# A change to a kernel

A Trainium2 kernel in Tile for eight cores. Each change is traced through the code before it is run; then its result is given, and at the end why.

## The inputs

From the reference program:

~~~python
kernel_name = 'mk_adaln_d1_jaxref_r4_60af2d'
~~~

The reference program's inputs, by name, type and shape, before any split over the cores:

~~~text
L0_attn_x: bfloat16 [4, 2048, 256]
L0_attn_Wq: bfloat16 [256, 256]
L0_attn_Wk: bfloat16 [256, 256]
L0_attn_Wv: bfloat16 [256, 256]
L0_attn_Wo: bfloat16 [256, 256]
L0_attn_bo: bfloat16 [256]
L0_attn_proj: bfloat16 [16, 64, 16]
L0_ffn_router_prob: bfloat16 [4, 512, 4]
L0_ffn_norm_w: bfloat16 [256]
L0_ffn_norm_b: bfloat16 [256]
L0_ffn_q_w: bfloat16 [256, 256]
L0_ffn_q_b: bfloat16 [256]
L0_ffn_k_w: bfloat16 [256, 256]
L0_ffn_k_b: bfloat16 [256]
L0_ffn_v_w: bfloat16 [256, 256]
L0_ffn_v_b: bfloat16 [256]
L0_ffn_o_w: bfloat16 [256, 256]
L0_ffn_o_b: bfloat16 [256]
L0_c: bfloat16 [4, 256]
L0_wmod: bfloat16 [256, 1536]
~~~

## The kernel

This version passes the check below.

~~~python
import numpy as np
import ml_dtypes
import concourse.bass as bass
from concourse import mybir
from concourse.libnrt import (
    TRN2_NUM_CORES_PER_NODE,
    PhysicalAddress,
    get_dma_mask_from_physical,
    logical_to_physical_core_id,
)
BF = mybir.dt.bfloat16
F32 = mybir.dt.float32
ALU = mybir.AluOpType
ACTF = mybir.ActivationFunctionType
AX = mybir.AxisListType
ET = mybir.EngineType
GAMMA = 0.7
EPS_F = 1e-6
EPS_LN = 1e-5
QBLOCKS = [(0, 512), (512, 256), (768, 256)]
def input_shard_spec():
    return {
        "L0_attn_x": (("core_a", "core_b"), "hbm", None),
        "L0_c": (("core_a", "core_b"), None),
    }
def _const_bf16():
    ident = np.eye(128, dtype=np.float32)
    ind = np.zeros((128, 1024), np.float32)
    for h in range(16):
        ind[h, h * 64:(h + 1) * 64] = -1.0
        ind[16 + h, h * 64:(h + 1) * 64] = -1.0
    ind8 = np.zeros((128, 8), np.float32)
    for h in range(8):
        ind8[h * 16:(h + 1) * 16, h] = 0.5
    m2 = np.zeros((128, 34), np.float32)
    m2[0:64, 0:16] = 1.0
    m2[64:128, 16:32] = 1.0
    m2[0:64, 32] = 1.0
    m2[64:128, 33] = 1.0
    return np.concatenate([ident, ind, ind8, m2], axis=1).astype(ml_dtypes.bfloat16)
def _const_f32():
    p = np.arange(128)
    out = np.zeros((8, 128, 15 + 512), np.float32)
    within = np.where(p < 32, p, np.where((p >= 64) & (p < 96), p - 32, 10000))
    main = (within < 64)
    for r in range(8):
        for seg in range(2):
            m = 256 >> (2 * (r % 2) + seg)
            for c in range(2):
                out[r, :, seg * 2 + c] = (c * 128 + p) < m
            for pair in range(4):
                out[r, :, 4 + seg * 4 + pair] = (pair * 64 + within) < m
            out[r, :, 15 + seg * 256:15 + (seg + 1) * 256] = (np.arange(256) < m)[None, :]
        out[r, :, 12] = main
        out[r, :, 13] = np.where(main, -3.0e38, 0.0)
        out[r, :, 14] = np.where(main, GAMMA, -2.0 * GAMMA)
    return out
def _phys(rank_logical, node_id_4):
    return logical_to_physical_core_id(rank_logical, node_id_4, trn_type="TRN2")
def _engines(src, dst, count):
    free = get_dma_mask_from_physical(src, dst)
    mine = [e for e in range(16) if free >> e & 1][:count]
    return sum(1 << e for e in mine), len(mine)
def kernel(tc, ins, outs):
    nc = tc.nc
    out = outs[0]
    node = TRN2_NUM_CORES_PER_NODE
    cb_t = nc.inline_tensor(_const_bf16(), name="cst_b")
    cf_t = nc.inline_tensor(_const_f32(), name="cst_f")
    IN = {k.replace("L0_", ""): v for k, v in ins.items()}
    NB = len(QBLOCKS)
    with (
        tc.sbuf_pool(name="sb", bufs=1) as sb,
        tc.sbuf_pool(name="wk", bufs=2) as wk,
        tc.psum_pool(name="ps", bufs=2) as ps,
    ):
        KVloc = sb.tile([128, 8, 33], F32, name="KVloc")
        KVrem = sb.tile([128, 8, 33], F32, name="KVrem")
        KL = [sb.tile([128, 4, 512], BF, name=f"KL{g}") for g in range(2)]
        KR = [sb.tile([128, 4, 512], BF, name=f"KR{g}") for g in range(2)]
        VL = [sb.tile([128, 4, 8, 64], BF, name=f"VL{g}") for g in range(2)]
        VR = [sb.tile([128, 4, 8, 64], BF, name=f"VR{g}") for g in range(2)]
        OUTS = [sb.tile([128, n // 128, 256], BF, name=f"OUT{j}") for j, (_, n) in enumerate(QBLOCKS)]
        OREC = [nc.dram_tensor(f"orec{j}", [8, n // 128, 128, 256], BF) for j, (_, n) in enumerate(QBLOCKS)]
        coll = tc.collective(
            replica_groups=[list(range(8))],
            shared_outs=[KVrem[:]] + [t[:] for t in KR + VR + OREC],
            sems=3 + NB,
        )
        with coll as cc:
            s_kv, s_g0, s_g1 = cc.sems[:3]
            s_out = cc.sems[3:]
            def big(name="big"):
                return ps.tile([128, 1024], F32, tag="big", name=name)
            def mm(name="mm"):
                return ps.tile([128, 512], F32, tag="mm", name=name)
            def mmb(name="mmb"):
                return ps.tile([128, 512], BF, tag="mm", name=name)
            def acc(name="acc"):
                return ps.tile([128, 512], F32, tag="acc", name=name)
            nc.scalar.preload_act_table_set("natural_log_exp_and_others")
            X = sb.tile([128, 8, 256], BF, name="X")
            xv = IN["attn_x"][0].rearrange("(t p) d -> p t d", p=128)
            CBI = sb.tile([128, 128], BF, name="CBI")
            CB = sb.tile([128, 1066], BF, name="CB")
            CF = sb.tile([128, 527], F32, name="CF")
            WN = {}
            def load_w(eng, key):
                t = sb.tile([128, 2, 256], BF, name="wn_" + key)
                eng.dma_start(out=t[:], in_=IN[key].rearrange("(c p) d -> p c d", p=128))
                WN[key] = t
            nc.sync.dma_start(out=X[:, 0:4, :], in_=xv[:, 0:4, :])
            cT = sb.tile([128, 2], BF, name="cT")
            nc.scalar.dma_start(out=cT[:], in_=IN["c"][0].rearrange("(k p) -> p k", p=128))
            nc.scalar.dma_start(out=X[:, 4:8, :], in_=xv[:, 4:8, :])
            nc.sync.dma_start(out=CBI[:], in_=cb_t[:, 0:128])
            load_w(nc.sync, "attn_Wk")
            WM = sb.tile([128, 2, 1536], BF, name="WM")
            wmv = IN["wmod"].rearrange("(k p) n -> p k n", p=128)
            PJ = sb.tile([128, 8, 16], BF, name="PJ")
            nc.scalar.dma_start(
                out=PJ[:],
                in_=IN["attn_proj"].rearrange("h m d -> (h m) d").rearrange("(j p) d -> p j d", p=128),
            )
            nc.sync.dma_start(out=WM[:, :, 0:512], in_=wmv[:, :, 0:512])
            nc.sync.dma_start(out=CB[:], in_=cb_t[:, 128:1194])
            load_w(nc.sync, "attn_Wv")
            load_w(nc.sync, "attn_Wq")
            nc.sync.dma_start(out=WM[:, :, 512:1536], in_=wmv[:, :, 512:1536])
            load_w(nc.sync, "attn_Wo")
            pid = nc.sync.partition_id()
            nc.sync.dma_start(out=CF[:], in_=cf_t[bass.ds(pid, 1), :, :].rearrange("o p f -> (o p) f"))
            BO = sb.tile([128, 256], BF, name="BO")
            OB = sb.tile([128, 256], BF, name="OB")
            nc.sync.dma_start(out=BO[:], in_=IN["attn_bo"][:].unsqueeze(0).to_broadcast([128, 256]))
            NWC = sb.tile([128, 2], BF, name="NWC")
            NBC = sb.tile([128, 2], BF, name="NBC")
            nc.sync.dma_start(out=NWC[:], in_=IN["ffn_norm_w"].rearrange("(k p) -> p k", p=128))
            nc.sync.dma_start(out=NBC[:], in_=IN["ffn_norm_b"].rearrange("(k p) -> p k", p=128))
            for key in ("ffn_k_w", "ffn_q_w", "ffn_v_w", "ffn_o_w"):
                load_w(nc.sync, key)
            nc.sync.dma_start(out=OB[:], in_=IN["ffn_o_b"][:].unsqueeze(0).to_broadcast([128, 256]))
            QBb = sb.tile([128, 4], BF, name="QBb")
            VBb = sb.tile([128, 4], BF, name="VBb")
            nc.gpsimd.memset(VBb[:], 0.0)
            qbv = IN["ffn_q_b"].rearrange("(r a d) -> a d r", a=2, d=32)
            vbv = IN["ffn_v_b"].rearrange("(r a d) -> a d r", a=2, d=32)
            for a in range(2):
                for du in range(2):
                    nc.sync.dma_start(out=QBb[a * 64 + du * 32:a * 64 + du * 32 + 32, :], in_=qbv[a])
                nc.sync.dma_start(out=VBb[a * 64:a * 64 + 32, :], in_=vbv[a])
            ident = CBI[:]
            IND = CB[:, 0:1024]
            IND8 = CB[:, 1024:1032]
            M2 = CB[:, 1032:1066]
            qlim = CF[:, 13:14]
            coef = CF[:, 14:15]
            PJN = sb.tile([128, 2, 4, 128], BF, name="PJN")
            nc.vector.memset(PJN[:], 0.0)
            epsT = sb.tile([128, 1], F32, name="epsT")
            nc.vector.memset(epsT[:], EPS_LN)
            ones_b = sb.tile([128, 128], BF, name="ones_b")
            nc.gpsimd.memset(ones_b[:], 1.0)
            ST = {}
            for nm in ("K", "Q"):
                ST[nm] = sb.tile([128, 1024], BF, name="ST" + nm)
                nc.vector.memset(ST[nm][:], 0.0)
            V1 = sb.tile([128, 8, 8, 33], BF, name="V1")
            nc.gpsimd.memset(V1[:, :, :, 32:33], 1.0)
            PJv = PJ[:].rearrange("p (c j) d -> p c j d", c=2)
            for j in range(4):
                for a in range(2):
                    nc.gpsimd.tensor_copy(
                        out=PJN[a * 64:a * 64 + 64, :, j, (2 * j + a) * 16:(2 * j + a) * 16 + 16],
                        in_=PJv[a * 64:a * 64 + 64, :, j, :],
                    )
            e0 = sb.tile([128, 2], F32, name="e0")
            sil = sb.tile([128, 2], BF, name="sil")
            nc.scalar.activation(e0[:], cT[:], ACTF.Exp, scale=-1.0)
            nc.vector.tensor_scalar(e0[:], e0[:], 1.0, None, ALU.add)
            nc.vector.reciprocal(e0[:], e0[:])
            nc.vector.tensor_tensor(sil[:], cT[:], e0[:], ALU.mult)
            WT = {}
            def wtrans(key):
                tp = mmb("tr_w")
                for ic in range(2):
                    for oc in range(2):
                        nc.tensor.transpose(
                            tp[:, ic * 256 + oc * 128:ic * 256 + (oc + 1) * 128],
                            WN[key][:, oc, ic * 128:(ic + 1) * 128], ident,
                        )
                return tp
            def wplain(key):
                tp = wtrans(key)
                t = sb.tile([128, 2, 256], BF, name="wt_" + key)
                nc.scalar.copy(t[:].rearrange("p a b -> p (a b)"), tp[:])
                WT[key] = t
            st6 = sb.tile([128, 8, 6], F32, name="st6")
            mv = sb.tile([128, 8, 2], F32, name="mv")
            rs = sb.tile([128, 8], F32, name="rs")
            xh = sb.tile([128, 8, 256], BF, name="xh", tag="xh")
            hT = [sb.tile([128, 1024], BF, name=f"hT{c}") for c in range(2)]
            def rstd(dst, var):
                nc.scalar.activation(dst, var, ACTF.Ln, bias=epsT[:])
                nc.scalar.activation(dst, dst, ACTF.Exp, scale=-0.5)
            MC = sb.tile([128, 4], F32, name="MC")
            def mod_cols():
                mc = mm("modc")
                for i in range(4):
                    for k in range(2):
                        nc.tensor.matmul(
                            mc[:, i:i + 1], WM[:, k, i * 128:(i + 1) * 128], sil[:, k:k + 1],
                            start=(k == 0), stop=(k == 1),
                        )
                nc.vector.tensor_copy(out=MC[:, 0:2], in_=mc[:, 0:2])
                nc.vector.tensor_scalar(MC[:, 2:4], mc[:, 2:4], 1.0, None, ALU.add)
            def ln1(g):
                for t in range(4 * g, 4 * g + 4):
                    nc.vector.bn_stats(st6[:, t, :], X[:, t, :])
                    nc.vector.bn_aggr(mv[:, t, :], st6[:, t, :])
                rstd(rs[:, 4 * g:4 * g + 4], mv[:, 4 * g:4 * g + 4, 1])
                for t in range(4 * g, 4 * g + 4):
                    nc.vector.tensor_scalar(
                        xh[:, t, :], X[:, t, :], mv[:, t, 0:1], rs[:, t:t + 1], ALU.subtract, ALU.mult
                    )
                if g == 0:
                    mod_cols()
                for c in range(2):
                    tp = mmb("tr_h")
                    for i in range(4):
                        nc.tensor.transpose(
                            tp[:, i * 128:(i + 1) * 128], xh[:, 4 * g + i, c * 128:(c + 1) * 128], ident
                        )
                    nc.scalar.activation(
                        hT[c][:, g * 512:(g + 1) * 512], tp[:], ACTF.Identity,
                        bias=MC[:, c:c + 1], scale=MC[:, 2 + c:3 + c],
                    )
            wplain("attn_Wk")
            ln1(0)
            ln1(1)
            PD = [sb.tile([128, 512], BF, name=f"PD{c}") for c in range(2)]
            for c in range(2):
                tp = mmb("tr_p")
                for j in range(4):
                    nc.tensor.transpose(tp[:, j * 128:(j + 1) * 128], PJN[:, c, j, :], ident)
                nc.scalar.copy(PD[c][:], tp[:])
            MX = {n: sb.tile([128, 8, 16], F32, name="MX" + n) for n in "KQ"}
            FT = {n: [sb.tile([128, 1024], BF, name=f"FT{n}{c}") for c in range(2)] for n in "KQ"}
            SQ = {n: [sb.tile([128, 1024], BF, name=f"SQ{n}{c}", tag=f"SQ{c}") for c in range(2)] for n in "KQ"}
            def proj_T(n, g):
                w = WT["attn_W" + n.lower()]
                sl = slice(g * 512, (g + 1) * 512)
                for c in range(2):
                    p = acc("pT") if n == "K" else mm("pT")
                    for ic in range(2):
                        nc.tensor.matmul(
                            p[:], w[:, ic, c * 128:(c + 1) * 128], hT[ic][:, sl],
                            start=(ic == 0), stop=(ic == 1),
                        )
                    nc.scalar.activation(FT[n][c][:, sl], p[:], ACTF.Copy, scale=0.25)
                    sq = nc.gpsimd if n == "K" else nc.vector
                    sq.tensor_tensor(SQ[n][c][:, sl], FT[n][c][:, sl], FT[n][c][:, sl], ALU.mult)
            def pass1(n, g):
                for i in range(4):
                    t = 4 * g + i
                    b = big("xw1")
                    for c in range(2):
                        nc.tensor.matmul(
                            b[:, c * 512:(c + 1) * 512], FT[n][c][:, t * 128:(t + 1) * 128], PD[c][:],
                            start=True, stop=True,
                        )
                    nc.vector.tensor_reduce(
                        MX[n][:, t, :], b[:].rearrange("p (h m) -> p h m", m=64), AX.X, ALU.max
                    )
                nn = mm("nn")
                for i in range(4):
                    t = 4 * g + i
                    for c in range(2):
                        nc.tensor.matmul(
                            nn[:, i * 16 + c * 8:i * 16 + c * 8 + 8],
                            SQ[n][c][:, t * 128:(t + 1) * 128], IND8, start=True, stop=True,
                        )
                sh = wk.tile([128, 4, 16], F32, name="sh")
                shb = wk.tile([128, 4, 32], BF, name="shb")
                nc.vector.tensor_tensor(
                    sh[:], MX[n][:, 4 * g:4 * g + 4, :],
                    nn[:, 0:64].rearrange("p (t h) -> p t h", h=16), ALU.add,
                )
                nc.vector.tensor_copy(out=shb[:, :, 0:16], in_=sh[:])
                nc.vector.tensor_tensor(shb[:, :, 16:32], sh[:], shb[:, :, 0:16], ALU.subtract)
                tp = mmb("tr_s")
                for i in range(4):
                    nc.tensor.transpose(tp[0:32, i * 128:(i + 1) * 128], shb[:, i, :], ident)
                nc.vector.tensor_copy(out=ST[n][0:32, g * 512:(g + 1) * 512], in_=tp[0:32, :])
            def vproj(t):
                p = mm("vp")
                for ic in range(2):
                    nc.tensor.matmul(
                        p[:, 0:256], hT[ic][:, t * 128:(t + 1) * 128], WT["attn_Wv"][:, ic, :],
                        start=(ic == 0), stop=(ic == 1),
                    )
                nc.scalar.copy(V1[:, t, :, 0:32], p[:, 0:256].rearrange("p (r d) -> p r d", d=32))
            def pass2K(t):
                b = big("xw2")
                for c in range(2):
                    nc.tensor.matmul(
                        b[:, c * 512:(c + 1) * 512], FT["K"][c][:, t * 128:(t + 1) * 128], PD[c][:],
                        start=True, stop=False,
                    )
                    nc.tensor.matmul(
                        b[:, c * 512:(c + 1) * 512], ST["K"][:, t * 128:(t + 1) * 128],
                        IND[:, c * 512:(c + 1) * 512], start=False, stop=True,
                    )
                ek = wk.tile([128, 1024], BF, name="ek")
                nc.scalar.activation(ek[:], b[:], ACTF.Exp)
                for p in range(8):
                    nc.tensor.matmul(
                        kvacc[:, p * 33:p * 33 + 33], ek[:, p * 128:(p + 1) * 128], V1[:, t, p, :],
                        start=(t == 0 and p == 0), stop=(t == 7 and p == 7), skip_group_check=True,
                    )
            proj_T("K", 0)
            pass1("K", 0)
            proj_T("K", 1)
            wplain("attn_Wv")
            wplain("attn_Wq")
            for t in range(4):
                vproj(t)
            pass1("K", 1)
            for t in range(4, 8):
                vproj(t)
            for g in range(2):
                nc.gpsimd.memset(VL[g][:, :, :, 32:64], 1.0)
            silb = sb.tile([128, 2, 128], BF, name="silb")
            for k in range(2):
                nc.vector.tensor_copy(out=silb[:, k, :], in_=sil[:, k:k + 1].to_broadcast([128, 128]))
            MR = sb.tile([128, 4, 256], F32, name="MR")
            for s in range(2):
                mr = mm("modr")
                for k in range(2):
                    nc.tensor.matmul(
                        mr[:], silb[:, k, :], WM[:, k, 512 + s * 512:1024 + s * 512],
                        start=(k == 0), stop=(k == 1),
                    )
                nc.scalar.copy(MR[:, 2 * s:2 * s + 2, :].rearrange("p a b -> p (a b)"), mr[:])
            SBr = MR[:, 1, :]
            CB1 = sb.tile([128, 256], F32, name="CB1")
            nc.vector.tensor_scalar(CB1[:], MR[:, 2, :], 1.0, None, ALU.add)
            def clamp(i, name, eng):
                dst = sb.tile([128, 256], F32, name=name)
                sg = wk.tile([128, 256], F32, name="sg")
                ab = wk.tile([128, 256], F32, name="ab")
                eng.tensor_scalar(sg[:], MR[:, i, :], 0.0, 2.0, ALU.is_ge, ALU.mult)
                eng.tensor_scalar(sg[:], sg[:], -1.0, None, ALU.add)
                eng.tensor_tensor(ab[:], sg[:], MR[:, i, :], ALU.mult)
                eng.tensor_scalar(ab[:], ab[:], 0.25, None, ALU.max)
                eng.tensor_tensor(dst[:], sg[:], ab[:], ALU.mult)
                return dst
            GA = clamp(0, "GA", nc.vector)
            WOG = sb.tile([128, 2, 256], BF, name="WOG")
            tp = wtrans("attn_Wo")
            for ic in range(2):
                nc.vector.tensor_tensor(WOG[:, ic, :], tp[:, ic * 256:(ic + 1) * 256], GA[:], ALU.mult)
            BOG = sb.tile([128, 256], F32, name="BOG")
            nc.gpsimd.tensor_tensor(BOG[:], BO[:], GA[:], ALU.mult)
            X1 = sb.tile([128, 8, 256], F32, name="X1")
            for t in range(8):
                nc.gpsimd.tensor_tensor(X1[:, t, :], X[:, t, :], BOG[:], ALU.add)
            NWM = sb.tile([128, 4], F32, name="NWM")
            NBM = sb.tile([128, 4], F32, name="NBM")
            nwf = sb.tile([128, 2], F32, name="nwf")
            nc.vector.tensor_copy(out=nwf[:], in_=NWC[:])
            for s in range(2):
                nc.vector.tensor_tensor(NWM[:, 2 * s:2 * s + 2], NWC[:], CF[:, 2 * s:2 * s + 2], ALU.mult)
                nc.vector.tensor_tensor(NBM[:, 2 * s:2 * s + 2], NBC[:], CF[:, 2 * s:2 * s + 2], ALU.mult)
            QB = sb.tile([128, 4], F32, name="QB")
            nc.vector.tensor_copy(out=QB[:], in_=QBb[:])
            WD = {}
            for key in ("ffn_k_w", "ffn_q_w"):
                tp = wtrans(key)
                t = sb.tile([128, 2, 512], BF, name="wd_" + key)
                tv = t[:].rearrange("p c (a u d) -> p (c a) u d", u=2, d=32)
                src = tp[:].rearrange("p (a d) -> p a d", d=32)
                nc.scalar.copy(tv[:, :, 0, :], src)
                nc.vector.tensor_copy(out=tv[:, :, 1, :], in_=src)
                WD[key] = t
            wplain("ffn_v_w")
            KW2 = sb.tile([128, 2, 512], BF, name="KW2", tag="kw2")
            for ic in range(2):
                nc.scalar.activation(
                    KW2[:, ic, :], WD["ffn_k_w"][:, ic, :], ACTF.Square, scale=nwf[:, ic:ic + 1]
                )
            sgp = mm("sig")
            for p in range(4):
                for ic in range(2):
                    nc.tensor.matmul(
                        sgp[:, p:p + 1], KW2[:, ic, p * 128:(p + 1) * 128], ones_b[:, 0:1],
                        start=(ic == 0), stop=(ic == 1),
                    )
            KBI = sb.tile([128, 4], F32, name="KBI")
            nc.vector.tensor_scalar(KBI[:], sgp[:, 0:4], 1e-30, None, ALU.add)
            nc.scalar.activation(KBI[:], KBI[:], ACTF.Ln)
            nc.scalar.activation(KBI[:], KBI[:], ACTF.Exp, scale=0.5)
            nc.vector.tensor_scalar(KBI[:], KBI[:], coef, None, ALU.mult)
            nc.vector.memset(WD["ffn_k_w"][:].rearrange("p c (a u d) -> p (c a) u d", u=2, d=32)[:, :, 1, :], 0.0)
            kvacc = acc("kvacc")
            for t in range(8):
                pass2K(t)
            vs = acc("vs")
            for t in range(8):
                nc.tensor.matmul(
                    vs[:, 0:264], ones_b[:], V1[:, t, :, :].rearrange("p a b -> p (a b)"),
                    start=(t == 0), stop=(t == 7),
                )
            kvf = KVloc[:].rearrange("p a b -> p (a b)")
            nc.vector.tensor_scalar(kvf, vs[:, 0:264], EPS_F, None, ALU.mult)
            nc.vector.tensor_tensor(kvf, kvf, kvacc[:, 0:264], ALU.add)
            NE = 16
            def pair_send(transfers, sem):
                for arm in tc.SwitchCoreId([ET.Pool], n=4 * node):
                    lg = arm.logical
                    base = lg - lg % 8
                    me = arm.pa.phys
                    dst = _phys(base + ((lg % 8) ^ 1), arm.node_id_4)
                    mask, cnt = _engines(me, dst, NE)
                    assert cnt == NE, cnt
                    pa = PhysicalAddress.from_phys(dst)
                    for o, i in transfers:
                        cc.remote_dma(o, i, remote_sem=sem, pid=pa.pnc, routing_id=pa.rid, dma_engine_mask=mask)
            pair_send([(KVrem[:], KVloc[:])], s_kv)
            cc.wait_inc(s_kv, NE, acquire=[KVrem[:]])
            EQ = sb.tile([128, 8, 1024], BF, name="EQ")
            def pass2Q(g):
                sl = slice(g * 512, (g + 1) * 512)
                for p2 in range(4):
                    b = big("xwq")
                    for i in range(2):
                        p = 2 * p2 + i
                        c = p // 4
                        nc.tensor.matmul(
                            b[:, i * 512:(i + 1) * 512], PD[c][:, (p % 4) * 128:(p % 4 + 1) * 128],
                            FT["Q"][c][:, sl], start=True, stop=False,
                        )
                        nc.tensor.matmul(
                            b[:, i * 512:(i + 1) * 512], IND[:, p * 128:(p + 1) * 128],
                            ST["Q"][:, sl], start=False, stop=True,
                        )
                    nc.scalar.activation(
                        EQ[:, 2 * p2:2 * p2 + 2, sl], b[:].rearrange("p (a b) -> p a b", a=2), ACTF.Exp
                    )
            proj_T("Q", 0)
            pass1("Q", 0)
            pass2Q(0)
            KVB = sb.tile([128, 8, 34], BF, name="KVB")
            KVE = sb.tile([128, 8, 34], BF, name="KVE")
            nc.vector.tensor_tensor(KVloc[:], KVloc[:], KVrem[:], ALU.add)
            nc.vector.tensor_tensor(
                KVB[:, :, 0:32], KVloc[:, :, 0:32], M2[:, 0:32].unsqueeze(1).to_broadcast([128, 8, 32]), ALU.mult
            )
            nc.vector.tensor_tensor(
                KVB[:, :, 32:34], KVloc[:, :, 32:33].to_broadcast([128, 8, 2]),
                M2[:, 32:34].unsqueeze(1).to_broadcast([128, 8, 2]), ALU.mult,
            )
            nc.vector.tensor_scalar(
                KVE[:].rearrange("p a b -> p (a b)"), KVB[:].rearrange("p a b -> p (a b)"), EPS_F, None, ALU.mult
            )
            H2 = sb.tile([128, 8, 256], F32, name="H2")
            Y2 = sb.tile([128, 8, 256], BF, name="Y2", tag="xh")
            sa1 = sb.tile([128, 8, 6], F32, name="sa1")
            ma1 = sb.tile([128, 8, 2], F32, name="ma1")
            ra1 = sb.tile([128, 8], F32, name="ra1")
            sa2 = sb.tile([128, 8, 6], F32, name="sa2")
            ma2 = sb.tile([128, 8, 2], F32, name="ma2")
            ra2 = sb.tile([128, 8], F32, name="ra2")
            XN = [[sb.tile([128, 512], BF, name=f"XN{g}{c}") for c in range(2)] for g in range(2)]
            QA = [sb.tile([128, 4, 512], BF, name=f"QA{g}") for g in range(2)]
            def attn1(t):
                a = acc("nd") if t < 4 else mm("nd")
                for p in range(8):
                    nc.tensor.matmul(
                        a[:, p * 34:(p + 1) * 34], EQ[:, p, t * 128:(t + 1) * 128], KVB[:, p, :],
                        start=(p == 0), stop=False, skip_group_check=True,
                    )
                nc.tensor.matmul(
                    a[:, 0:272], ones_b[:], KVE[:].rearrange("p a b -> p (a b)"),
                    start=False, stop=True, skip_group_check=True,
                )
                av = a[:, 0:272].rearrange("p (r f) -> p r f", f=34)
                dn = wk.tile([128, 8, 2], F32, name="dn")
                nc.vector.tensor_scalar(dn[:], av[:, :, 32:34], 64.0 * EPS_F, None, ALU.add)
                nc.vector.reciprocal(dn[:], dn[:])
                at = wk.tile([128, 256], BF, name="at")
                nc.vector.tensor_tensor(
                    at[:].rearrange("p (r a d) -> p r a d", a=2, d=16),
                    av[:, :, 0:32].rearrange("p r (a d) -> p r a d", a=2),
                    dn[:].unsqueeze(3).to_broadcast([128, 8, 2, 16]), ALU.mult,
                )
                tp = mmb("tr_a")
                for c in range(2):
                    nc.tensor.transpose(tp[:, c * 128:(c + 1) * 128], at[:, c * 128:(c + 1) * 128], ident)
                aT = wk.tile([128, 256], BF, name="aT")
                nc.scalar.copy(aT[:], tp[:, 0:256])
                wo = mm("wo")
                for c in range(2):
                    nc.tensor.matmul(
                        wo[:, 0:256], aT[:, c * 128:(c + 1) * 128], WOG[:, c, :], start=(c == 0), stop=(c == 1)
                    )
                nc.vector.tensor_tensor(X1[:, t, :], wo[:, 0:256], X1[:, t, :], ALU.add)
                nc.vector.bn_stats(sa1[:, t, :], X1[:, t, :])
                nc.vector.bn_aggr(ma1[:, t, :], sa1[:, t, :])
                rstd(ra1[:, t:t + 1], ma1[:, t, 1:2])
                nc.vector.scalar_tensor_tensor(
                    H2[:, t, :], X1[:, t, :], ma1[:, t, 0:1], CB1[:], ALU.subtract, ALU.mult
                )
                nc.vector.scalar_tensor_tensor(
                    H2[:, t, :], H2[:, t, :], ra1[:, t:t + 1], SBr, ALU.mult, ALU.add
                )
                nc.vector.bn_stats(sa2[:, t, :], H2[:, t, :])
                nc.vector.bn_aggr(ma2[:, t, :], sa2[:, t, :])
                rstd(ra2[:, t:t + 1], ma2[:, t, 1:2])
                nc.vector.tensor_scalar(
                    Y2[:, t, :], H2[:, t, :], ma2[:, t, 0:1], ra2[:, t:t + 1], ALU.subtract, ALU.mult
                )
            def qkv(g):
                for c in range(2):
                    tp = mmb("tr_y")
                    for i in range(4):
                        nc.tensor.transpose(
                            tp[:, i * 128:(i + 1) * 128], Y2[:, 4 * g + i, c * 128:(c + 1) * 128], ident
                        )
                    if g == 0 and c == 0:
                        nc.scalar.activation(
                            XN[g][c][:], tp[:], ACTF.Identity,
                            bias=NBM[:, 2 * g + c:2 * g + c + 1], scale=NWM[:, 2 * g + c:2 * g + c + 1],
                        )
                    else:
                        nc.vector.tensor_scalar(
                            XN[g][c][:], tp[:], NWM[:, 2 * g + c:2 * g + c + 1],
                            NBM[:, 2 * g + c:2 * g + c + 1], ALU.mult, ALU.add,
                        )
                def kq(p):
                    if g == 0:
                        b = big("qk")
                        m = [b[:, 0:512], b[:, 512:1024]]
                    else:
                        m = [mm("qk1")[:], mm("qk2")[:]]
                    for i, key in enumerate(("ffn_k_w", "ffn_q_w")):
                        for ic in range(2):
                            nc.tensor.matmul(
                                m[i], WD[key][:, ic, p * 128:(p + 1) * 128], XN[g][ic][:],
                                start=(ic == 0), stop=(ic == 1),
                            )
                    if g == 0:
                        nc.scalar.activation(KL[g][:, p, :], m[0], ACTF.Identity, bias=KBI[:, p:p + 1])
                    else:
                        nc.vector.tensor_scalar(KL[g][:, p, :], m[0], KBI[:, p:p + 1], None, ALU.add)
                    nc.vector.tensor_scalar(QA[g][:, p, :], m[1], QB[:, p:p + 1], qlim, ALU.add, ALU.max)
                def vv(i):
                    m = mm("v2")
                    for ic in range(2):
                        nc.tensor.matmul(
                            m[:, 0:256], XN[g][ic][:, i * 128:(i + 1) * 128], WT["ffn_v_w"][:, ic, :],
                            start=(ic == 0), stop=(ic == 1),
                        )
                    src = m[:, 0:256].rearrange("p (h d) -> p h d", d=32)
                    if g == 0:
                        nc.scalar.copy(VL[g][:, i, :, 0:32], src)
                    else:
                        nc.vector.tensor_copy(out=VL[g][:, i, :, 0:32], in_=src)
                for p in range(4):
                    kq(p)
                    vv(p)
                pair_send([(KR[g][:], KL[g][:]), (VR[g][:], VL[g][:])], (s_g0, s_g1)[g])
                cc.wait_inc((s_g0, s_g1)[g], 2 * NE, acquire=[KR[g][:], VR[g][:]])
            for t in range(4):
                attn1(t)
            proj_T("Q", 1)
            pass1("Q", 1)
            pass2Q(1)
            qkv(0)
            for t in range(4, 8):
                attn1(t)
            qkv(1)
            OT = [sb.tile([128, 4, n], BF, name=f"OT{j}") for j, (_, n) in enumerate(QBLOCKS)]
            for j in range(NB):
                nc.vector.memset(OT[j][:], 0.0)
            PART = [sb.tile([128, 512], F32, name=f"PART{p}") for p in range(4)]
            OWS = []
            RC = []
            def out_weights():
                late = sb.tile([128, 1], BF, name="late")
                gate = nc.gpsimd.tensor_copy(out=late[:], in_=QA[1][:, 3, 0:1])
                with tc.issue_after(gate.ins):
                    out_weights_body()
            def out_weights_body():
                GB = clamp(3, "GB", nc.gpsimd)
                GBM = [sb.tile([128, 256], F32, name=f"GBM{s}") for s in range(2)]
                for s in range(2):
                    nc.gpsimd.tensor_tensor(GBM[s][:], GB[:], CF[:, 15 + s * 256:15 + (s + 1) * 256], ALU.mult)
                    OWS.append(sb.tile([128, 4, 256], BF, name=f"OWS{s}"))
                    RC.append(sb.tile([128, 256], F32, name=f"RC{s}"))
                OWN = sb.tile([128, 2, 512], BF, name="OWN", tag="kw2")
                nc.gpsimd.memset(OWN[:], 0.0)
                nc.gpsimd.tensor_copy(
                    out=OWN[:].rearrange("p c (a u d) -> p (c a) u d", u=2, d=32)[:, :, 0, :],
                    in_=WN["ffn_o_w"][:].rearrange("p c (a d) -> p (c a) d", d=32),
                )
                for p2 in range(2):
                    tp = mmb("tr_o")
                    for i in range(2):
                        for oc in range(2):
                            nc.tensor.transpose(
                                tp[:, i * 256 + oc * 128:i * 256 + (oc + 1) * 128],
                                OWN[:, oc, (2 * p2 + i) * 128:(2 * p2 + i + 1) * 128], ident,
                            )
                    for i in range(2):
                        for s in range(2):
                            p = 2 * p2 + i
                            nc.vector.scalar_tensor_tensor(
                                OWS[s][:, p, :], tp[:, i * 256:(i + 1) * 256],
                                CF[:, 4 + s * 4 + p:5 + s * 4 + p], GBM[s][:], ALU.mult, ALU.mult,
                            )
                VBB = sb.tile([128, 4, 128], BF, name="VBB")
                for p in range(4):
                    nc.gpsimd.tensor_copy(out=VBB[:, p, :], in_=VBb[:, p:p + 1].to_broadcast([128, 128]))
                for s in range(2):
                    rp = mm("rc")
                    for p in range(4):
                        nc.tensor.matmul(
                            rp[:, 0:256], VBB[:, p, :], OWS[s][:, p, :], start=(p == 0), stop=(p == 3)
                        )
                    nc.gpsimd.tensor_tensor(RC[s][:], OB[:], GBM[s][:], ALU.mult)
                    nc.vector.tensor_tensor(RC[s][:], RC[s][:], rp[:, 0:256], ALU.add)
                for t in range(8):
                    nc.gpsimd.tensor_tensor(H2[:, t, :], H2[:, t, :], GB[:], ALU.mult)
                    nc.gpsimd.tensor_tensor(X1[:, t, :], X1[:, t, :], H2[:, t, :], ALU.add)
                    nc.gpsimd.tensor_tensor(X1[:, t, :], X1[:, t, :], RC[t // 4][:], ALU.add)
            LOC0 = [(0, 0, i) for i in range(4)]
            REM0 = [(1, 0, i) for i in range(4)]
            LATE = [(0, 1, i) for i in range(4)] + [(1, 1, i) for i in range(4)]
            steps = []
            def add_steps(j, p, kbs, first, last, kind):
                n = QBLOCKS[j][1]
                m = 512 // n
                for i in range(0, len(kbs), m):
                    steps.append(
                        dict(j=j, p=p, kbs=kbs[i:i + m], start=first and i == 0,
                             stop=last and i + m >= len(kbs), kind=kind)
                    )
            for p in (0, 2):
                add_steps(0, p, LOC0, True, False, 0)
                add_steps(0, p + 1, LOC0, True, False, 0)
                add_steps(0, p, REM0, False, True, 0)
                add_steps(0, p + 1, REM0, False, True, 0)
            for p in range(4):
                add_steps(0, p, LATE, True, True, 1)
            for j in range(1, NB):
                for p in range(4):
                    add_steps(j, p, LOC0 + REM0 + LATE, True, True, 2)
            accs = {}
            def emit_qk(st):
                j, p, n = st["j"], st["p"], QBLOCKS[st["j"]][1]
                q0 = QBLOCKS[j][0]
                g, qs = q0 // 512, slice(q0 % 512, q0 % 512 + n)
                b = big("sc")
                for i, (rem, kg, kk) in enumerate(st["kbs"]):
                    Ks = (KL, KR)[rem][kg]
                    for ab in range(2):
                        rows = slice(ab * 64, ab * 64 + 64)
                        nc.tensor.matmul(
                            b[:, ab * 512 + i * n:ab * 512 + (i + 1) * n], Ks[rows, p, kk * 128:(kk + 1) * 128],
                            QA[g][rows, p, qs], start=True, stop=True, skip_group_check=True,
                        )
                st["b"] = b
            def emit_exp(st):
                P = wk.tile([128, 1024], BF, name="P", bufs=3)
                nc.scalar.activation(P[:], st["b"][:], ACTF.Exp, scale=0.0625)
                st["P"] = P
            def emit_pv(st):
                j, p, n = st["j"], st["p"], QBLOCKS[st["j"]][1]
                if st["start"]:
                    accs[p] = acc("pv")
                a = accs[p]
                for i, (rem, kg, kk) in enumerate(st["kbs"]):
                    Vs = (VL, VR)[rem][kg]
                    for ab in range(2):
                        nc.tensor.matmul(
                            a[ab * 64:ab * 64 + 64, 0:n], Vs[:, kk, 2 * p + ab, :],
                            st["P"][:, ab * 512 + i * n:ab * 512 + (i + 1) * n],
                            start=st["start"] and i == 0, stop=st["stop"] and i == len(st["kbs"]) - 1,
                            skip_group_check=True,
                        )
                if not st["stop"]:
                    return
                if st["kind"] == 0:
                    nc.vector.tensor_copy(out=PART[p][:], in_=a[:])
                    return
                if st["kind"] == 1:
                    nc.vector.tensor_tensor(PART[p][:], PART[p][:], a[:], ALU.add)
                    a = PART[p]
                R = wk.tile([128, 512], F32, name="R")
                nc.vector.reciprocal(R[:, 0:n], a[:, 0:n])
                for ab in range(2):
                    o = ab * 64
                    nc.vector.tensor_tensor(
                        OT[j][o:o + 32, p, :], a[o:o + 32, 0:n], R[o + 32:o + 64, 0:n], ALU.mult
                    )
                if p == 3:
                    finish_block(j)
            def finish_block(j):
                q0, n = QBLOCKS[j]
                g = q0 // 512
                for i in range(n // 128):
                    m = mm("op")
                    for p in range(4):
                        nc.tensor.matmul(
                            m[:, 0:256], OT[j][:, p, i * 128:(i + 1) * 128], OWS[g][:, p, :],
                            start=(p == 0), stop=(p == 3),
                        )
                    nc.vector.tensor_tensor(OUTS[j][:, i, :], m[:, 0:256], X1[:, q0 // 128 + i, :], ALU.add)
                NEO = 16
                for arm in tc.SwitchCoreId([ET.Pool], n=4 * node):
                    lg = arm.logical
                    r = lg % 8
                    dst = _phys(lg - r, arm.node_id_4)
                    if r == 0:
                        total = sum(
                            _engines(_phys(lg + s, arm.node_id_4), dst, NEO)[1] for s in range(1, 8)
                        )
                        cc.wait_inc(s_out[j], total, acquire=[OREC[j][:]])
                        continue
                    mask, cnt = _engines(arm.pa.phys, dst, NEO)
                    pa = PhysicalAddress.from_phys(dst)
                    cc.remote_dma(
                        OREC[j][r].rearrange("t p d -> p t d"), OUTS[j][:], remote_sem=s_out[j],
                        pid=pa.pnc, routing_id=pa.rid, dma_engine_mask=mask,
                    )
                ov = out.rearrange("b (u s) d -> (b u) s d", u=2)[:, q0:q0 + n, :]
                for arm in tc.SwitchCoreId([ET.SP], n=4 * node):
                    if arm.logical % 8 != 0:
                        continue
                    nc.sync.dma_start(out=ov[0].rearrange("(t p) d -> p t d", p=128), in_=OUTS[j][:])
                    nc.sync.dma_start(
                        out=ov[1:8], in_=OREC[j][1:8].rearrange("r t p d -> r (t p) d")
                    )
            emit_qk(steps[0])
            emit_qk(steps[1])
            for i, st in enumerate(steps):
                emit_exp(st)
                if i + 2 < len(steps):
                    emit_qk(steps[i + 2])
                emit_pv(st)
                if i == 36:
                    out_weights()
~~~

## The check

Each version is built for the chip and then run in the instruction-level simulator with its race detector on. The run must end, and the outputs must be finite and agree with the reference within bounds. A version can fail by a data race, a semaphore race, a deadlock, NaN or inf, wrong values, a read of memory that it has not written, or a refusal by the build. The simulator fills memory that was never written with NaN and refuses most reads of bytes that still belong to an earlier tile. Tile gives a tile its slot at its first write; tiles of one tag take their slots in the order in which the code first writes them, while other ready work may be reordered; a deadlock over slots is found when the kernel is built.

## Change 1, to the kernel above

~~~diff
--- before.py
+++ after.py
@@ -247,6 +247,7 @@
             MX = {n: sb.tile([128, 8, 16], F32, name="MX" + n) for n in "KQ"}
             FT = {n: [sb.tile([128, 1024], BF, name=f"FT{n}{c}") for c in range(2)] for n in "KQ"}
             SQ = {n: [sb.tile([128, 1024], BF, name=f"SQ{n}{c}", tag=f"SQ{c}") for c in range(2)] for n in "KQ"}
+            NN = {n: sb.tile([128, 8, 16], F32, name="NN" + n) for n in "KQ"}
             def proj_T(n, g):
                 w = WT["attn_W" + n.lower()]
                 sl = slice(g * 512, (g + 1) * 512)
@@ -258,8 +259,19 @@
                             start=(ic == 0), stop=(ic == 1),
                         )
                     nc.scalar.activation(FT[n][c][:, sl], p[:], ACTF.Copy, scale=0.25)
-                    sq = nc.gpsimd if n == "K" else nc.vector
-                    sq.tensor_tensor(SQ[n][c][:, sl], FT[n][c][:, sl], FT[n][c][:, sl], ALU.mult)
+                    if n == "K":
+                        nc.gpsimd.tensor_tensor(SQ[n][c][:, sl], FT[n][c][:, sl], FT[n][c][:, sl], ALU.mult)
+                    else:
+                        nc.scalar.activation(SQ[n][c][:, sl], p[:], ACTF.Square, scale=0.25)
+                nn = mm("nn")
+                for i in range(4):
+                    t = 4 * g + i
+                    for c in range(2):
+                        nc.tensor.matmul(
+                            nn[:, i * 16 + c * 8:i * 16 + c * 8 + 8],
+                            SQ[n][c][:, t * 128:(t + 1) * 128], IND8, start=True, stop=True,
+                        )
+                nc.scalar.copy(NN[n][:, 4 * g:4 * g + 4, :], nn[:, 0:64].rearrange("p (t h) -> p t h", h=16))
             def pass1(n, g):
                 for i in range(4):
                     t = 4 * g + i
@@ -272,34 +284,29 @@
                     nc.vector.tensor_reduce(
                         MX[n][:, t, :], b[:].rearrange("p (h m) -> p h m", m=64), AX.X, ALU.max
                     )
-                nn = mm("nn")
-                for i in range(4):
-                    t = 4 * g + i
-                    for c in range(2):
-                        nc.tensor.matmul(
-                            nn[:, i * 16 + c * 8:i * 16 + c * 8 + 8],
-                            SQ[n][c][:, t * 128:(t + 1) * 128], IND8, start=True, stop=True,
-                        )
                 sh = wk.tile([128, 4, 16], F32, name="sh")
                 shb = wk.tile([128, 4, 32], BF, name="shb")
-                nc.vector.tensor_tensor(
-                    sh[:], MX[n][:, 4 * g:4 * g + 4, :],
-                    nn[:, 0:64].rearrange("p (t h) -> p t h", h=16), ALU.add,
-                )
-                nc.vector.tensor_copy(out=shb[:, :, 0:16], in_=sh[:])
-                nc.vector.tensor_tensor(shb[:, :, 16:32], sh[:], shb[:, :, 0:16], ALU.subtract)
+                nc.gpsimd.tensor_tensor(
+                    sh[:], MX[n][:, 4 * g:4 * g + 4, :], NN[n][:, 4 * g:4 * g + 4, :], ALU.add
+                )
+                nc.gpsimd.tensor_copy(out=shb[:, :, 0:16], in_=sh[:])
+                nc.gpsimd.tensor_tensor(shb[:, :, 16:32], sh[:], shb[:, :, 0:16], ALU.subtract)
                 tp = mmb("tr_s")
                 for i in range(4):
                     nc.tensor.transpose(tp[0:32, i * 128:(i + 1) * 128], shb[:, i, :], ident)
-                nc.vector.tensor_copy(out=ST[n][0:32, g * 512:(g + 1) * 512], in_=tp[0:32, :])
-            def vproj(t):
+                nc.scalar.copy(ST[n][0:32, g * 512:(g + 1) * 512], tp[0:32, :])
+            def vproj(t2):
                 p = mm("vp")
-                for ic in range(2):
-                    nc.tensor.matmul(
-                        p[:, 0:256], hT[ic][:, t * 128:(t + 1) * 128], WT["attn_Wv"][:, ic, :],
-                        start=(ic == 0), stop=(ic == 1),
-                    )
-                nc.scalar.copy(V1[:, t, :, 0:32], p[:, 0:256].rearrange("p (r d) -> p r d", d=32))
+                for u in range(2):
+                    t = 2 * t2 + u
+                    for ic in range(2):
+                        nc.tensor.matmul(
+                            p[:, u * 256:(u + 1) * 256], hT[ic][:, t * 128:(t + 1) * 128], WT["attn_Wv"][:, ic, :],
+                            start=(ic == 0), stop=(ic == 1),
+                        )
+                nc.scalar.copy(
+                    V1[:, 2 * t2:2 * t2 + 2, :, 0:32], p[:].rearrange("p (t r d) -> p t r d", t=2, d=32)
+                )
             def pass2K(t):
                 b = big("xw2")
                 for c in range(2):
@@ -321,15 +328,64 @@
             proj_T("K", 0)
             pass1("K", 0)
             proj_T("K", 1)
+            pass1("K", 1)
             wplain("attn_Wv")
+            for t2 in range(4):
+                vproj(t2)
+            kvacc = acc("kvacc")
+            for t in range(4):
+                pass2K(t)
             wplain("attn_Wq")
-            for t in range(4):
-                vproj(t)
-            pass1("K", 1)
+            proj_T("Q", 0)
             for t in range(4, 8):
-                vproj(t)
-            for g in range(2):
-                nc.gpsimd.memset(VL[g][:, :, :, 32:64], 1.0)
+                pass2K(t)
+            vs = acc("vs")
+            for t in range(8):
+                nc.tensor.matmul(
+                    vs[:, 0:264], ones_b[:], V1[:, t, :, :].rearrange("p a b -> p (a b)"),
+                    start=(t == 0), stop=(t == 7),
+                )
+            kvf = KVloc[:].rearrange("p a b -> p (a b)")
+            nc.vector.tensor_scalar(kvf, vs[:, 0:264], EPS_F, None, ALU.mult)
+            nc.vector.tensor_tensor(kvf, kvf, kvacc[:, 0:264], ALU.add)
+            NE = 16
+            def pair_send(transfers, sem):
+                for arm in tc.SwitchCoreId([ET.Pool], n=4 * node):
+                    lg = arm.logical
+                    base = lg - lg % 8
+                    me = arm.pa.phys
+                    dst = _phys(base + ((lg % 8) ^ 1), arm.node_id_4)
+                    mask, cnt = _engines(me, dst, NE)
+                    assert cnt == NE, cnt
+                    pa = PhysicalAddress.from_phys(dst)
+                    for o, i in transfers:
+                        cc.remote_dma(o, i, remote_sem=sem, pid=pa.pnc, routing_id=pa.rid, dma_engine_mask=mask)
+            pair_send([(KVrem[:], KVloc[:])], s_kv)
+            cc.wait_inc(s_kv, NE, acquire=[KVrem[:]])
+            EQ = sb.tile([128, 8, 1024], BF, name="EQ")
+            def pass2Q(g):
+                sl = slice(g * 512, (g + 1) * 512)
+                for p2 in range(4):
+                    b = big("xwq")
+                    for i in range(2):
+                        p = 2 * p2 + i
+                        c = p // 4
+                        nc.tensor.matmul(
+                            b[:, i * 512:(i + 1) * 512], PD[c][:, (p % 4) * 128:(p % 4 + 1) * 128],
+                            FT["Q"][c][:, sl], start=True, stop=False,
+                        )
+                        nc.tensor.matmul(
+                            b[:, i * 512:(i + 1) * 512], IND[:, p * 128:(p + 1) * 128],
+                            ST["Q"][:, sl], start=False, stop=True,
+                        )
+                    nc.scalar.activation(
+                        EQ[:, 2 * p2:2 * p2 + 2, sl], b[:].rearrange("p (a b) -> p a b", a=2), ACTF.Exp
+                    )
+            pass1("Q", 0)
+            pass2Q(0)
+            proj_T("Q", 1)
+            pass1("Q", 1)
+            pass2Q(1)
             silb = sb.tile([128, 2, 128], BF, name="silb")
             for k in range(2):
                 nc.vector.tensor_copy(out=silb[:, k, :], in_=sil[:, k:k + 1].to_broadcast([128, 128]))
@@ -347,8 +403,8 @@
             nc.vector.tensor_scalar(CB1[:], MR[:, 2, :], 1.0, None, ALU.add)
             def clamp(i, name, eng):
                 dst = sb.tile([128, 256], F32, name=name)
-                sg = wk.tile([128, 256], F32, name="sg")
-                ab = wk.tile([128, 256], F32, name="ab")
+                sg = wk.tile([128, 256], F32, name="sg", bufs=1)
+                ab = wk.tile([128, 256], F32, name="ab", bufs=1)
                 eng.tensor_scalar(sg[:], MR[:, i, :], 0.0, 2.0, ALU.is_ge, ALU.mult)
                 eng.tensor_scalar(sg[:], sg[:], -1.0, None, ALU.add)
                 eng.tensor_tensor(ab[:], sg[:], MR[:, i, :], ALU.mult)
@@ -402,54 +458,6 @@
             nc.scalar.activation(KBI[:], KBI[:], ACTF.Exp, scale=0.5)
             nc.vector.tensor_scalar(KBI[:], KBI[:], coef, None, ALU.mult)
             nc.vector.memset(WD["ffn_k_w"][:].rearrange("p c (a u d) -> p (c a) u d", u=2, d=32)[:, :, 1, :], 0.0)
-            kvacc = acc("kvacc")
-            for t in range(8):
-                pass2K(t)
-            vs = acc("vs")
-            for t in range(8):
-                nc.tensor.matmul(
-                    vs[:, 0:264], ones_b[:], V1[:, t, :, :].rearrange("p a b -> p (a b)"),
-                    start=(t == 0), stop=(t == 7),
-                )
-            kvf = KVloc[:].rearrange("p a b -> p (a b)")
-            nc.vector.tensor_scalar(kvf, vs[:, 0:264], EPS_F, None, ALU.mult)
-            nc.vector.tensor_tensor(kvf, kvf, kvacc[:, 0:264], ALU.add)
-            NE = 16
-            def pair_send(transfers, sem):
-                for arm in tc.SwitchCoreId([ET.Pool], n=4 * node):
-                    lg = arm.logical
-                    base = lg - lg % 8
-                    me = arm.pa.phys
-                    dst = _phys(base + ((lg % 8) ^ 1), arm.node_id_4)
-                    mask, cnt = _engines(me, dst, NE)
-                    assert cnt == NE, cnt
-                    pa = PhysicalAddress.from_phys(dst)
-                    for o, i in transfers:
-                        cc.remote_dma(o, i, remote_sem=sem, pid=pa.pnc, routing_id=pa.rid, dma_engine_mask=mask)
-            pair_send([(KVrem[:], KVloc[:])], s_kv)
-            cc.wait_inc(s_kv, NE, acquire=[KVrem[:]])
-            EQ = sb.tile([128, 8, 1024], BF, name="EQ")
-            def pass2Q(g):
-                sl = slice(g * 512, (g + 1) * 512)
-                for p2 in range(4):
-                    b = big("xwq")
-                    for i in range(2):
-                        p = 2 * p2 + i
-                        c = p // 4
-                        nc.tensor.matmul(
-                            b[:, i * 512:(i + 1) * 512], PD[c][:, (p % 4) * 128:(p % 4 + 1) * 128],
-                            FT["Q"][c][:, sl], start=True, stop=False,
-                        )
-                        nc.tensor.matmul(
-                            b[:, i * 512:(i + 1) * 512], IND[:, p * 128:(p + 1) * 128],
-                            ST["Q"][:, sl], start=False, stop=True,
-                        )
-                    nc.scalar.activation(
-                        EQ[:, 2 * p2:2 * p2 + 2, sl], b[:].rearrange("p (a b) -> p a b", a=2), ACTF.Exp
-                    )
-            proj_T("Q", 0)
-            pass1("Q", 0)
-            pass2Q(0)
             KVB = sb.tile([128, 8, 34], BF, name="KVB")
             KVE = sb.tile([128, 8, 34], BF, name="KVE")
             nc.vector.tensor_tensor(KVloc[:], KVloc[:], KVrem[:], ALU.add)
@@ -573,16 +581,11 @@
                 cc.wait_inc((s_g0, s_g1)[g], 2 * NE, acquire=[KR[g][:], VR[g][:]])
             for t in range(4):
                 attn1(t)
-            proj_T("Q", 1)
-            pass1("Q", 1)
-            pass2Q(1)
             qkv(0)
             for t in range(4, 8):
                 attn1(t)
             qkv(1)
             OT = [sb.tile([128, 4, n], BF, name=f"OT{j}") for j, (_, n) in enumerate(QBLOCKS)]
-            for j in range(NB):
-                nc.vector.memset(OT[j][:], 0.0)
             PART = [sb.tile([128, 512], F32, name=f"PART{p}") for p in range(4)]
             OWS = []
             RC = []
@@ -590,6 +593,8 @@
                 late = sb.tile([128, 1], BF, name="late")
                 gate = nc.gpsimd.tensor_copy(out=late[:], in_=QA[1][:, 3, 0:1])
                 with tc.issue_after(gate.ins):
+                    for j in range(NB):
+                        nc.gpsimd.memset(OT[j][:], 0.0)
                     out_weights_body()
             def out_weights_body():
                 GB = clamp(3, "GB", nc.gpsimd)
@@ -749,5 +754,5 @@
                 if i + 2 < len(steps):
                     emit_qk(steps[i + 2])
                 emit_pv(st)
-                if i == 36:
+                if i == 16:
                     out_weights()
~~~

### Trace

1. The hunks, in order.
 - `NN` is added: two SBUF tiles [128, 8, 16] F32, 512 bytes per partition each, in pool `sb`.
 - `proj_T`: the Q square moves to ScalarE reading PSUM `p`. The `nn` matmuls (tag `mm`) move in from `pass1`, with a scalar copy into `NN`.
 - `pass1`: the three `sh`/`shb` operations move to GpSimd, and the `ST` copy moves to ScalarE.
 - `vproj` handles two token tiles in one `mm` bank.
 - The driver section is reordered: `pass2K`, `vs`, `pair_send` of `KVloc`, `EQ`, and both Q halves come earlier. The loop `nc.gpsimd.memset(VL[g][:, :, :, 32:64], 1.0)` is deleted.
 - `sg` and `ab` get `bufs=1`.
 - The old K/Q section and the late Q half are removed.
 - The `OT` memsets move into `out_weights` on GpSimd, and its trigger moves from `i == 36` to `i == 16`.

2. `NN` and the squares. `nn` columns run from 0 to 63: for i=0, c=0 the slice is 0:8, and for i=3, c=1 it is 56:64. The copy takes `nn[:, 0:64]` viewed as [128, 4, 16] into `NN[n][:, 4*g:4*g+4, :]`, so the shapes match. For g=0 rows 0..3 are filled, for g=1 rows 4..7, and `pass1(n, g)` reads exactly those. Every `pass1(n, g)` has its `proj_T(n, g)` emitted earlier. For Q, `Square` with `scale=0.25` gives (0.25p)² in fp32 rounded to bf16. The former value squared the bf16-rounded `FT`, so only rounding differs. `Square` is already used in this kernel for `KW2`.

3. Are the moved operands legal on GpSimd? The Trainium skill's PSUM page says GpSimd cannot touch PSUM. The former add read `nn` directly, which would be illegal there. The new one reads `MX` and `NN`, both SBUF, and `sh`, `shb` are SBUF too. The PSUM source `tp[0:32, :]` is copied by `nc.scalar.copy`, which may read PSUM. Legal.

4. `vproj(t2)`. For t2=0, u=0 writes columns 0:256 with two matmuls and closes; u=1 then writes 256:512 with `start` on ic=0. The start flag clears bits over the whole bank, but the PSUM page says it clears bits and not data. The u=0 sum is already complete, so its data stand. The output view [128, 2, 8, 32] matches `V1[:, 0:2, :, 0:32]`; t2=3 fills tiles 6 and 7. Column 32 of `V1` still has its own memset to 1.0.

5. PSUM slots. Tag `acc` has two slots: the K projections take four tiles in turn, each released after its readers. Then `kvacc` takes one and stays open over t=0..7, while `proj_T("Q", 0)` uses `mm` because of `acc("pT") if n == "K" else mm("pT")`. `vs` takes the other. Both are released by the two `kvf` operations before `acc("nd")`. The inserted `wplain` and Q projection need only `mm`, so no circle is formed. `kvacc` is assigned before the first `pass2K` call, so the closure finds it.

6. Tag `SQ{c}` has one slot shared by K and Q. The last K reader is the `nn` group in `proj_T("K", 1)`, emitted before the first Q write in `proj_T("Q", 0)`. That waits on finished work only. `sg` with one slot is filled once for `GA` and once for `GB`; the second fill waits for the first clamp's reads, which are emitted far earlier.

7. `OT` and the trigger. `add_steps` for block 0 gives 16 steps for p=0,1 and 16 for p=2,3, then LATE gives eight steps per p from step 32. The first `kind == 1` stop is step 39, which writes `OT[0]`. `out_weights()` at i=16 is therefore emitted before any `OT` write, and the memset precedes the partial writes in program order. Outside `out_weights_body`, `OWS` is read first by `finish_block(0)` at step 63. At i=16 `X1` and `H2` are complete from `attn1(7)`, since `qkv(1)` is earlier. The `mm` uses in `out_weights_body` take no `acc` slot while `accs[2]` is open. This closes.

8. Does the removed `VL` memset reappear anywhere? The deleted lines are `for g in range(2):` and `nc.gpsimd.memset(VL[g][:, :, :, 32:64], 1.0)`. The added text in that hunk goes from `proj_T("Q", 0)` to the `vs` group, `pair_send`, `pass2Q` and `silb`; none of it names `VL`. The GpSimd memsets added in `out_weights` name only `OT[j]`.

9. Who else writes `VL`? It is declared as `sb.tile([128, 4, 8, 64], BF, name=f"VL{g}")`, with its own name and no shared tag. Its only remaining writers are in `vv(i)`: `nc.scalar.copy(VL[g][:, i, :, 0:32], src)` for g=0 and `nc.vector.tensor_copy(out=VL[g][:, i, :, 0:32], in_=src)` for g=1. For i=0, i=2 and i=3 alike these fill d = 0..31 of each of eight heads. Elements 32..63, 64 bytes of each 128-byte head row, are never written on any schedule.

10. Who reads those bytes? First `pair_send([(KR[g][:], KL[g][:]), (VR[g][:], VL[g][:])], ...)` in `qkv(0)`, whose source is all of `VL[0]`. Then `emit_pv` feeds `Vs[:, kk, 2 * p + ab, :]`, all 64 columns, as the stationary operand. The columns 32..63 are the ones that produced the softmax denominators: `R[o + 32:o + 64, 0:n]` is the reciprocal of accumulator rows 32..63. With the ones gone, the denominators come from unwritten memory. `KL` by contrast is fully written by `kq`.

11. Could the remote copy be filled by the partner? `VR[g]` receives the partner's `VL[g]`, which is equally unwritten in those columns, so no core supplies ones.

12. The KV exchange: `KVrem` is acquired by `wait_inc(s_kv, NE, ...)` before the `KVloc` add, and its semaphore and count of 16 are unchanged. The moved `pair_send` definition precedes its first call.

13. Weighing. The reordering, the PSUM slots and the `OT` move all hold up. The missing `VL` fill is certain, on all eight cores, first met when `qkv(0)` sends `VL[0]` or when `emit_pv` reads it. NaN in the denominators would follow from the same cause, but the read of never-written bytes comes before any output. The forecast is a failure as a read of unwritten memory.

Verdict before the run: it reads memory that it has not written, or goes out of bounds (chance of passing: 3 in 100).

### Result

The version read memory that it had not written, or went out of bounds.

~~~text
concourse.bass_interp.WorkerFailure: Worker process crashed during simulation: 1 (exit code 1), 2 (exit code 1), 3 (exit code 1), 4 (exit code 1), 5 (exit code 1), 6 (exit code 1), 7 (exit code 1), 8 (exit code 1)
Worker 1 raised RuntimeError: Attempt to read data for sbuf tensor VL0_109 (id: 12) accessed memory that's partially uninitialized
(The other workers' errors are in this exception's `raised`, and on stderr.)
~~~

## Trying a fix

Steps 8 to 10 found this fault. The message's `VL0_109` is `VL[0]`, and "partially uninitialized" fits elements 32..63 of each head, which lost their fill with the deleted memset. Workers 1 to 8 fail alike. `VL[1]` has the same gap, so both tiles need their ones back.

~~~diff
--- before.py
+++ after.py
@@ -333,4 +333,6 @@
             for t2 in range(4):
                 vproj(t2)
+            for g in range(2):
+                nc.gpsimd.memset(VL[g][:, :, :, 32:64], 1.0)
             kvacc = acc("kvacc")
             for t in range(4):
~~~

With `vv` filling 0..31 and the memset 32..63, all 64 elements of every head are written before the send and the `emit_pv` reads, and the denominators have their ones. No tile or semaphore count is added; the memset touches SBUF only. What remains is a fault the stop hid, such as in the `OT` clearing or the values of the Q squares; steps 2 to 7 recount as sound, so a pass is likely. Chance of passing: 90 in 100.

The patched version passed the check.

The pass confirms that the lost fill was the only fault the check meets; the patched version was not run on a chip. The patch cures the fault and takes back just the deletion of the memset; the reordering stays. The loop could as well stand ahead of `silb`, which still precedes `qkv(0)`. "Workers 1 to 8 fail alike" is shown only as to exit code 1: the printed error is worker 1's.

## Why change 1 failed

The rule that decides the case is that a read such as the send's or `emit_pv`'s of `VL[g]` here must find bytes already written; it comes from the check. Before the change, the memset met it for the half of each head row that `vv` leaves alone.

A chip would be harmed, by the code though not run: `nc.vector.reciprocal(R[:, 0:n], a[:, 0:n])` would divide by sums weighted with leftover SBUF contents.

The trace in hindsight. Steps 8 to 10 decided it. Step 8 is false in "goes from `proj_T("Q", 0)`": that hunk's additions begin at `pass1("K", 1)` and include `vproj` and `kvacc`, and they end at `pass2Q(1)`, so `silb` is an unchanged line and not added text. None names `VL`, so the conclusion holds. Step 10 is incomplete in "the reciprocal of accumulator rows 32..63": `o` is 0 or 64, so rows 96..127 serve as well. The step counts 32, 39 and 63 recount correctly. The patched version keeps the reordered driver, the `NN` copies, the PSUM slots and the trigger at 16, so its pass settles those doubts together, and for the simulator only.

To carry over. When a block of driver code is moved and rewritten, list each initialising memset among the deleted lines and find its replacement. For a tile whose later writers fill only a slice, check that every full-width reader, a remote send included, still finds the rest written.
